# A change to a kernel

A Trainium2 kernel in raw Bass. Each change is traced through the code before it is run; then its result is given, and at the end why.

## The inputs

From the reference program:

~~~python
kernel_name = 'mk_adaln_d1_jaxref_r4_9f3fa3'
~~~

The reference program's inputs, by name, type and shape:

~~~text
L0_attn_x: float32 [1, 4096, 256]
L0_attn_mem: float32 [64, 256]
L0_attn_wq: float32 [256, 256]
L0_attn_wk: float32 [256, 256]
L0_attn_wv: float32 [256, 256]
L0_attn_wo: float32 [256, 256]
L0_attn_w1: float32 [1024, 256]
L0_attn_b1: float32 [1024]
L0_attn_w2: float32 [256, 1024]
L0_attn_b2: float32 [256]
L0_attn_lin1: float32 [256, 256]
L0_attn_lin2: float32 [256, 256]
L0_attn_alpha: float32 []
L0_attn_theta: float32 []
L0_ffn_wg: float32 [64, 256]
L0_ffn_shared_w1: float32 [1536, 256]
L0_ffn_shared_w2: float32 [256, 768]
L0_ffn_expert_w1: float32 [64, 1536, 256]
L0_ffn_expert_w2: float32 [64, 256, 768]
L0_c: float32 [1, 256]
L0_wmod: float32 [256, 1536]
~~~

## The kernel

This version passes the check below. Parts that the changes do not touch are left out, as marked.

~~~python
import math
from contextlib import ExitStack
import concourse.bass as bass
from concourse import mybir
F32 = mybir.dt.float32
F32R = mybir.dt.float32r
BF16 = mybir.dt.bfloat16
I32 = mybir.dt.int32
U32 = mybir.dt.uint32
ALU = mybir.AluOpType
ACT = mybir.ActivationFunctionType
AX = mybir.AxisListType.X
P = 128
D = 256
DC = D // P
HID = 1024
# ... lines 17 to 20 left out
TOKENS = 4096
TILES = TOKENS // P
CH = 512
TPC = CH // P
CHUNKS = TOKENS // CH
# ... lines 26 to 28 left out
FFN = 768
FC = FFN // P
# ... lines 31 to 38 left out
def wait_past(engine, sem, value):
    if isinstance(value, int) and value <= 0:
        return
    engine.wait_ge(sem, value)
# ... lines 43 to 45 left out
def flat(a):
    names = "abcd"[:len(a.shape) - 1]
    return a.rearrange(f"p {' '.join(names)} -> p ({' '.join(names)})")
def mm_split(nc, out, w, x, first, last):
    pairs = ((w[0], x[0]), (w[0], x[1]), (w[1], x[0]))
    for i, (a, b) in enumerate(pairs):
        ins = nc.tensor.matmul(out, a, b, start=first and i == 0, stop=last and i == 2, skip_group_check=True)
    return ins
# ... lines 54 to 79 left out
    def sb(where, name, shape, dt=F32):
        return where.enter_context(nc.sbuf_tensor(name, shape, dt))
# ... lines 82 to 90 left out
        "b2c": sb(inner, "b2c", [P, DC]),
    }
def cut(pair, *at):
    return tuple(t[at] for t in pair)
def memory_stage(nc, T, buf, psum, S):
    with ExitStack() as ctx:
        def sb(name, shape, dt=F32):
            return ctx.enter_context(nc.sbuf_tensor("a_" + name, shape, dt))
        def split(name, shape):
            return sb(name + "_high", shape, F32R), sb(name + "_low", shape, F32R)
        w1T, w2T, mod, ident, b1c, b2c = (buf[k] for k in ("w1T", "w2T", "mod", "ident", "b1c", "b2c"))
# ... lines 102 to 121 left out
        om, dz, zb, sg = (buf["early"][:, p * HID:(p + 1) * HID] for p in range(4))
# ... lines 123 to 131 left out
        xTs = split("xT", [P, DC, P])
# ... lines 133 to 145 left out
        swaT = sb("swaT", [P, DC, P])
# ... lines 147 to 153 left out
        with ExitStack() as at_first:
            raw = [at_first.enter_context(nc.sbuf_tensor(f"a_raw{i}", [P, HID], F32))[:] for i in range(8)]
# ... lines 156 to 164 left out
        def bank(b, n=CH):
            return psum[b][:, 0:n]
# ... lines 167 to 169 left out
        def mm(out, lhsT, rhs, first, last):
            return nc.tensor.matmul(out, lhsT, rhs, start=first, stop=last, skip_group_check=True)
# ... lines 172 to 189 left out
        def _(sp):
# ... lines 191 to 224 left out
            def keep_swaT(n):
                if known(n, 1):
                    sp.wait_ge(S("swaT"), n + 1)
                    sp.dma_start(T["swaT"][bass.ds((n - 1) * P, P), :], flat(swaT[:])).then_inc(S("swaT_out"), 16)
# ... lines 229 to 262 left out
            sp.wait_ge(S("om"), LAST + 1)
# ... lines 264 to 271 left out
        def _(pool):
# ... lines 273 to 303 left out
            pool.iota(slot_id[:, 1:2], pattern=[[0, 1]], base=TOKENS + P, channel_multiplier=1).then_inc(S("slot_id"), 1)
# ... lines 305 to 315 left out
            def body(n, q, pairs):
# ... lines 317 to 325 left out
                pool.tensor_tensor(prob[:], prob[:], prec[:].unsqueeze(2).to_broadcast([P, HEADS, 2 * P]),
                                   ALU.mult).then_inc(S("prob"), 1)
                pool.wait_ge(S("sg"), n + 1)
                if known(n, 1):
                    wait_past(pool, S("hT_mm"), 2 * n)
                    wait_past(pool, S("h_low"), n)
                    pool.tensor_tensor(h[:], zb[:], sg[:], ALU.mult).then_inc(S("h"), 1)
                pool.wait_ge(S("om"), n + 1)
                pool.wait_ge(S("h"), n + 1)
                pool.tensor_tensor(om[:], h[:], om[:], ALU.mult).then_inc(S("h_om"), 1)
                pool.wait_ge(S("h_om"), n + 1)
                wait_past(pool, S("dz"), 2 * n)
                pool.tensor_tensor(gp[:], om[:], sg[:], ALU.add).then_inc(S("gp"), 1)
# ... lines 339 to 354 left out
        def _(act):
            act.wait_ge(S("cond_in"), 16)
            act.activation(cond_s[:], cond[:], ACT.Sigmoid).then_inc(S("cond_s"), 1)
            def weight_high(name, raw, high):
                act.wait_ge(S(name), 16)
                act.copy(high, raw).then_inc(S("w_high"), 1)
            def turned(n):
# ... lines 362 to 364 left out
                act.copy(flat(xT[:]), bank(6, D)).then_inc(S("xT"), 1)
                wait_past(act, S("z_mm"), 2 * n)
                act.copy(flat(xTs[0][:]), bank(6, D)).then_inc(S("xT_high"), 1)
            def normalise(n, p, loads):
                act.wait_ge(S(f"x_in{p}"), loads * 16)
                m = n - 1
                act.activation(psum[6][:, D:2 * D], x_in[p][:], ACT.Identity, scale=rstd[:, bass.ds(m, 1)],
                               bias=offset[:, bass.ds(m, 1)]).then_inc(S("xn"), 1)
            def error_high(m, pm):
                act.wait_ge(S("e"), m + 1)
                wait_past(act, S("dW_mm"), 4 * m - 4 - 4 * pm)
                act.copy(es[pm][0][:], e[:]).then_inc(S("e_high"), 1)
                act.wait_ge(S("eT_mm"), m + 1)
                wait_past(act, S("dh_mm"), 2 * m)
                act.copy(flat(eT[0][:]), bank(2, D)).then_inc(S("eT_high"), 1)
                wait_past(act, S("swaT_out"), (m - 1) * 16)
                act.copy(flat(swaT[:]), psum[2][:, D:2 * D]).then_inc(S("swaT"), 1)
            def dz_high(m, pm):
# ... lines 383 to 386 left out
                elif not known(m, 2):
                    act.wait_ge(S("stats"), CHUNKS)
# ... lines 389 to 392 left out
            def body(n, q, pairs):
# ... lines 394 to 405 left out
                if known(n, 1):
                    act.wait_ge(S("v_mm"), n + 1)
                    wait_past(act, S("o_mm"), n)
                    act.copy(v[:, p, :], bank(1, D)).then_inc(S("v"), 1)
# ... lines 410 to 412 left out
                act.copy(xms[q][0][:], xm[:]).then_inc(S("xm_high"), 1)
# ... lines 414 to 422 left out
                if not known(n, 1):
                    act.wait_ge(S("v_mm"), n + 1)
                    act.copy(v[:, p, :], bank(1, D)).then_inc(S("v"), 1)
# ... lines 426 to 428 left out
                act.activation(om[:], zb[:], ACT.Sigmoid, scale=-1.0).then_inc(S("om"), 1)
# ... lines 430 to 438 left out
                act.copy(flat(probT[:, 2:4, :, :]), bank(2)).then_inc(S("probT_hi"), 1)
                for g in range(2):
                    act.wait_ge(S("hT_mm"), 2 * n + g + 1)
                    wait_past(act, S("pred_mm"), n)
                    act.copy(flat(hT[0][:, 4 * g:4 * g + 4, :]), bank(3 + g)).then_inc(S("hT_high"), 1)
# ... lines 444 to 451 left out
                act.copy(hsp[p][0][:], h[:]).then_inc(S("h_high"), 1)
# ... lines 453 to 455 left out
                act.copy(swa[:], psum[7][:, D:2 * D]).then_inc(S("swa"), 1)
# ... lines 457 to 469 left out
            for g in range(4):
                if g == 2:
                    for k in range(DC):
                        act.wait_ge(S("w1_new"), k + 1)
                        act.copy(w1T[0][:, k, :], dW1T[:, k, :]).then_inc(S("w_high"), 1)
                act.wait_ge(S("w2T_mm"), g + 1)
                act.copy(flat(w2T[0][:, 2 * g:2 * g + 2, :]), bank(g)).then_inc(S("w_high"), 1)
        @block.vector
        def _(dve):
# ... lines 479 to 491 left out
            dve.tensor_tensor(cond_s[:], cond_s[:], cond[:], ALU.mult).then_inc(S("cond_silu"), 1)
# ... lines 493 to 500 left out
            def deviations(call, chunks):
# ... lines 502 to 504 left out
                dve.scalar_tensor_tensor(out=offset[:, cols], in0=moments[:, cols, 0], scalar=-1.0, in1=rstd[:, cols],
                                         op0=ALU.mult, op1=ALU.mult).then_inc(S("offset"), 1)
            def modulate(n):
                dve.wait_ge(S("xn"), n)
                xn = psum[6][:, D:2 * D]
                dve.tensor_tensor(xn, xn, mod[:, 1, :], ALU.mult).then_inc(S("xm_scaled"), 1)
# ... lines 511 to 519 left out
            def error_low(m, pm):
# ... lines 521 to 525 left out
                dve.wait_ge(S("swaT"), m + 1)
                dve.tensor_tensor(flat(eT[1][:]), bank(2, D), flat(eT[0][:]).bitcast(F32), ALU.subtract)\
                   .then_inc(S("eT_low"), 1)
            def grad_z(m):
# ... lines 530 to 533 left out
                for g in range(2):
                    dve.wait_ge(S("dh_mm"), 2 * m + g + 1)
                    dve.tensor_tensor(dz[:, g * CH:(g + 1) * CH], bank((7, 0)[g]), gp[:, g * CH:(g + 1) * CH],
                                      ALU.mult).then_inc(S("dz"), 1)
# ... lines 538 to 549 left out
            def body(n, q, pairs):
# ... lines 551 to 574 left out
                dve.tensor_scalar(npeak[:], peak[:], -1.0, None, ALU.mult).then_inc(S("npeak"), 1)
# ... lines 576 to 578 left out
                for g in range(2):
                    dve.wait_ge(S("z_mm"), 2 * n + g + 1)
                    wait_past(dve, S("h"), n)
                    wait_past(dve, S("om"), n)
# ... lines 583 to 592 left out
                if first:
# ... lines 594 to 597 left out
                    dve.tensor_tensor(h[:], zb[:], sg[:], ALU.mult).then_inc(S("h"), 1)
# ... lines 599 to 656 left out
            dve.tensor_scalar(step[:], theta[:], -1.0, None, ALU.mult).then_inc(S("rates"), 1)
# ... lines 658 to 664 left out
            for k in range(DC):
                dve.wait_ge(S("w2_kept"), k + 1)
                dve.scalar_tensor_tensor(out=dW2[:, k, :], in0=dW2[:, k, :], scalar=step[:, 0:1],
                                         in1=w2_again[k], op0=ALU.mult, op1=ALU.add).then_inc(S("w2_new"), 1)
            gather_dW(LAST + 1, dW1T, (5, 6, 7, 0))
            for k in range(DC):
                dve.wait_ge(S("dW"), 4 * LAST + 6 + 2 * k)
                dve.wait_ge(S("w1_kept"), k + 1)
                dve.scalar_tensor_tensor(out=dW1T[:, k, :], in0=dW1T[:, k, :], scalar=step[:, 0:1],
                                         in1=w1_again[k], op0=ALU.mult, op1=ALU.add).then_inc(S("w1_new"), 1)
            dve.wait_ge(S("db_mm"), 1)
            dve.tensor_scalar(db[:], bank(4, HC + DC), step[:, 0:1], None, ALU.mult).then_inc(S("db"), 1)
# ... lines 677 to 679 left out
            dve.scalar_tensor_tensor(out=b2c[:], in0=b2c[:], scalar=keep[:, 0:1], in1=db[:, HC:HC + DC],
                                     op0=ALU.mult, op1=ALU.add).then_inc(S("b_new"), 1)
# ... lines 682 to 693 left out
        def _(pe):
# ... lines 695 to 738 left out
            def gradient_w1(b, tiles, banks):
                pe.wait_ge(S("xm_low"), b - 1 + len(tiles))
                pe.wait_ge(S("dz_low"), 2 * (b - 1 + len(tiles)))
                for j in range(4):
                    yield j
                    for t, at in enumerate(tiles):
                        ins = mm_split(nc, bank(banks[j]),
                                       cut(xms[at], slice(None), slice((j // 2) * P, (j // 2 + 1) * P)),
                                       cut(dzs[t], slice(None), slice((j % 2) * CH, (j % 2 + 1) * CH)),
# ... lines 748 to 761 left out
            def values(n):
# ... lines 763 to 766 left out
                for k in range(DC):
                    ins = mm_split(nc, bank(1, D), cut(xTs, slice(None), k, slice(None)),
                                   cut(wv, slice(None), k, slice(None)), k == 0, k == DC - 1)
                ins.then_inc(S("v_mm"), 1)
            def hidden_layer(n, g, ks):
                for k in ks:
                    ins = mm_split(nc, bank(5 + g), cut(xTs, slice(None), k, slice(None)),
                                   cut(w1T, slice(None), k, slice(g * CH, (g + 1) * CH)), k == 0, k == DC - 1)
                if ks[-1] == DC - 1:
                    ins.then_inc(S("z_mm"), 1)
            def body(n, q, pairs):
# ... lines 778 to 782 left out
                for j in range(4):
                    for k in range(DC):
                        ins = mm(psum[0][:, j * P:(j + 1) * P], wqk[:, j // 2, k, (j % 2) * P:(j % 2 + 1) * P],
# ... lines 786 to 796 left out
                for c in range(DC):
                    for i, (left, right) in enumerate(((0, 0), (0, 1), (1, 0))):
                        for b in range(2):
                            rows = slice(b * DH, (b + 1) * DH)
                            ins = mm(psum[3 + b][:, c * D:(c + 1) * D], qT[left][rows, c, :], kT[right][rows, c, :, :],
# ... lines 802 to 843 left out
                for c in range(DC):
                    for t in range(2):
                        for b in range(2):
                            hd = 2 * c + b
                            ins = mm(psum[5][b * DH:(b + 1) * DH, c * P:(c + 1) * P],
# ... lines 849 to 853 left out
                for k in range(HC):
# ... lines 855 to 858 left out
                    ins = mm_split(nc, bank(7, D), cut(hT, slice(None), k, slice(None)),
                                   cut(w2T, slice(None), k, slice(None)), k == 0, k == HC - 1)
# ... lines 861 to 864 left out
                for k in range(DC):
                    ins = mm(psum[7][:, D:2 * D], oT[:, k, :], woT[:, k, :], k == 0, k == DC - 1)
# ... lines 867 to 884 left out
            for j in range(HC):
                mm(psum[4][:, j:j + 1], dz_sum[:, j * P:(j + 1) * P], ones[:, 0:1], True, True)
            for j in range(DC):
                ins = mm(psum[4][:, HC + j:HC + j + 1], e_sum[:, j * P:(j + 1) * P], ones[:, 0:1], True, True)
# ... lines 889 to 896 left out
def token_stage(nc, T, buf, psum, S):
    with ExitStack() as ctx:
        def sb(name, shape, dt=F32):
            return ctx.enter_context(nc.sbuf_tensor("b_" + name, shape, dt))
# ... lines 901 to 907 stand in the diff
        before = sb("before", [P, P], BF16)
        every = sb("every", [P, P], BF16)
        slot_base = sb("slot_base", [P, E])
# ... lines 911 to 913 left out
        xTs = split("xT", [P, TPC, D])
        swaT = sb("swaT", [P, TPC, D])
        hidden = buf["early"][:].rearrange("p (j n) -> p j n", j=HC)
        h2 = split("h2", [P, HC, CH])
        om = sb("om", [P, TPC, D])
        g1 = sb("g1", [P, TPC, D])
        g2 = sb("g2", [P, TPC, D])
        x = sb("x", [P, TPC, D])
        x2 = sb("x2", [P, TPC, D])
# ... lines 923 to 926 left out
        hm = sb("hm", [P, TPC, D])
        hT = sb("hT", [P, DC, CH])
        hTs = split("hT", [P, DC, CH])
# ... lines 930 to 946 left out
        def bank(b, n=CH):
            return psum[b][:, 0:n]
        def mm(out, lhsT, rhs, first, last):
            return nc.tensor.matmul(out, lhsT, rhs, start=first, stop=last, skip_group_check=True)
        def wide(a, n):
            return a.unsqueeze(2).to_broadcast([P, TPC, n])
        def rows_of(a):
# ... lines 954 to 961 stand in the diff
        s1_raw, at = [], 0
        for t in (row, buf["last_row"], hT):
            n = min(math.prod(t.shape[1:]), DC * 2 * FFN - at)
            s1_raw.append((slice(at, at + n), flat(t[:])[:, 0:n]))
            at += n
        s2_raw = hidden[:, 0:FC // 2, :].rearrange("p j n -> p (j n)")
        base = g2
        x_rows = T["x"].rearrange("(c t p) d -> p (c t) d", p=P, t=TPC)
        xT_tiles = T["xT"].rearrange("(c t p) d -> p (c t) d", p=P, t=TPC)
        swaT_tiles = T["swaT"].rearrange("(c t p) d -> p (c t) d", p=P, t=TPC)
# ... lines 972 to 978 left out
        def _(sp):
            def tiles(c):
                return bass.ds(c * TPC, TPC)
            def load_xT(c):
# ... lines 983 to 989 stand in the diff
                sp.dma_start(x[:], x_rows[:, tiles(c), :]).then_inc(S("x_in"), 16)
            def store(c):
# ... lines 992 to 1012 stand in the diff
            store(CHUNKS - 2)
            load(CHUNKS - 1)
            store(CHUNKS - 1)
            sp.wait_ge(S("gT_low"), CHUNKS * FC)
            sp.dma_start(buf["early"][:, 0:DC * 2 * FFN], T["e1T"][0].rearrange("p k f -> p (k f)"))\
              .then_inc(S("w1_first"), 16)
            sp.wait_ge(S("row_out"), (CHUNKS - 1) * LIST)
            sp.wait_ge(S("level0"), 16 * TPC)
            sp.dma_start(first_rows(buf), slot_rows(T, 0)).then_inc(S("x_first"), 16)
            sp.wait_ge(S("base_out"), 16 * (CHUNKS - 1))
# ... lines 1023 to 1025 left out
        def _(pool):
# ... lines 1027 to 1030 left out
            pool.affine_select(out=before[:], in_=before[:], compare_op=ALU.is_gt, fill=0.0, base=0,
                               pattern=[[1, P]], channel_multiplier=-1)
            pool.iota(slot_base[:], pattern=[[-CAP, E]], base=E * CAP, channel_multiplier=0,
                      allow_small_or_imprecise_dtypes=True)
            pool.iota(token[:], pattern=[[P, TPC]], base=0, channel_multiplier=1).then_inc(S("route_const"), 1)
            def tokens(c, row):
                if not isinstance(c, int) or c > 1:
# ... lines 1038 to 1051 left out
            with pool.Fori(2, CHUNKS) as c:
                tokens(c, row)
                scatter(c, row, index, range(TOPK), lambda k: S("row_out"))
            tokens(CHUNKS, buf["last_row"])
            scatter(CHUNKS, buf["last_row"], buf["last_index"], range(HELD), lambda k: S(f"level{k}"))
            pool.wait_ge(S("row_out"), (CHUNKS - 1) * LIST)
# ... lines 1058 to 1060 left out
        def _(act):
            def late(c):
                for g in range(2):
                    act.wait_ge(S("hT_mm"), 2 * c - 1 + g)
# ... lines 1065 to 1070 stand in the diff
            def copy_rows(c, hm, row):
                wait_past(act, S("row_out"), (c - 1) * LIST)
                act.copy(row[:, :, 0:D], hm[:]).then_inc(S("row_x"), 1)
            def late_shared(c, banks):
                def high(j):
                    act.wait_ge(S("gT"), (c - 1) * FC + j + 1)
                    act.copy(gTs[0][:, j, :], gT[:, j, :]).then_inc(S("gT_high"), 1)
                for j in range(FC):
                    act.wait_ge(S("sh_mm"), (c - 1) * 2 * FC + 2 * j + 1)
                    wait_past(act, S("gT"), (c - 1) * FC + max(j - 1, 0))
                    act.activation(sil[j % 2], bank(banks[2 * j]), ACT.Silu).then_inc(S("sil"), 1)
                    if j > 0:
                        high(j - 1)
                high(FC - 1)
# ... lines 1085 to 1093 stand in the diff
                        act.activation(hidden[:, j, :], bank(BANK_Z[j]), ACT.Silu, bias=b1c[:, j:j + 1])\
                           .then_inc(S("h2"), 1)
                    if j > 0:
                        act.wait_ge(S("h2"), c * HC + j)
                        wait_past(act, S("om_mm"), 2 * c)
                        act.copy(h2[0][:, j - 1, :], hidden[:, j - 1, :]).then_inc(S("h2_high"), 1)
                if after:
                    late(c)
                if not after:
# ... lines 1103 to 1113 stand in the diff
                        if g == 1:
# ... lines 1115 to 1122 stand in the diff
            act.copy(flat(s2T[0][:]), s2_raw).then_inc(S("s2_high"), 1)
            act.wait_ge(S("s2_low"), 1)
            body(1, True, True)
            with act.Fori(2, CHUNKS - 1) as c:
                body(c, True, True)
            body(CHUNKS - 1, True, False)
            late(CHUNKS)
            act.copy(buf["last_row"][:, :, 0:D], hm_last[:]).then_inc(S("row_x"), 1)
            late_shared(CHUNKS, BANK_END)
        @block.vector
        def _(dve):
            def clamps():
                dve.tensor_scalar(mod[:, 4, :], mod[:, 4, :], 1.0, None, ALU.add)
                clamp = g1
                for j, g in enumerate((2, 5)):
                    dve.scalar_tensor_tensor(out=clamp[:, j, :], in0=mod[:, g, :], scalar=-1.0, in1=mod[:, g, :],
                                             op0=ALU.mult, op1=ALU.max).then_inc(S("clamped"), 1)
                    dve.wait_ge(S("clamped"), 3 * j + 1)
                    dve.tensor_scalar(clamp[:, j, :], clamp[:, j, :], 0.25, None, ALU.max)
                    dve.tensor_scalar(mod[:, g, :], mod[:, g, :], 0.0, 2.0, ALU.is_ge, ALU.mult)\
                       .then_inc(S("clamped"), 1)
                    dve.wait_ge(S("clamped"), 3 * j + 2)
                    dve.scalar_tensor_tensor(out=mod[:, g, :], in0=mod[:, g, :], scalar=-1.0, in1=clamp[:, j, :],
                                             op0=ALU.add, op1=ALU.mult).then_inc(S("clamped"), 1)
                dve.wait_ge(S("clamped"), 6)
            dve.wait_ge(S("route_const"), 1)
            def low(out, raw, high):
                return dve.tensor_tensor(out, raw, high.bitcast(F32), ALU.subtract)
            def x_low(c):
                dve.wait_ge(S("xT_high"), c + 1)
                low(xTs[1][:], xT[:], xTs[0][:]).then_inc(S("xT_low"), 1)
            def h2_low(c):
                for g in range(4):
                    dve.wait_ge(S("h2_high"), c * HC + 2 * g + 2)
                    part = slice(2 * g, 2 * g + 2)
                    low(flat(h2[1][:, part, :]), flat(hidden[:, part, :]), flat(h2[0][:, part, :]))\
                        .then_inc(S("h2_low"), 1)
            def route(c, row):
# ... lines 1161 to 1166 left out
                low(flat(hTs[1][:]), flat(hT[:]), flat(hTs[0][:])).then_inc(S("hT_low"), 1)
# ... lines 1168 to 1172 left out
                dve.tensor_tensor(gate[:], gate[:], wide(grec[:], E), ALU.mult).then_inc(S("gate"), 1)
# ... lines 1174 to 1191 left out
                dve.tensor_tensor(row[:, :, D:D + E], gate[:], wide(wrec[:], E), ALU.mult).then_inc(S("weight"), 1)
            def slots_of(c, index):
# ... lines 1194 to 1201 left out
                dve.scalar_tensor_tensor(out=fits[:], in0=rank[:], scalar=float(CAP), in1=chosen[:],
                                         op0=ALU.is_lt, op1=ALU.mult)
# ... lines 1204 to 1206 left out
                dve.tensor_tensor(slot[:], slot[:], fits[:], ALU.mult).then_inc(S("slot"), 1)
                wait_apart(dve, S("slot"), c, S("passed_dve"))
                for t in range(TPC):
                    ins = dve.max(slot8[:, t, :], slot[:, t, :])
                ins.then_inc(S("slot8"), 1)
                dve.wait_ge(S("slot8"), c)
# ... lines 1213 to 1221 stand in the diff
                dve.tensor_tensor(g1[:], g1[:], g2[:], ALU.add).then_inc(S("merged"), 1)
            def gT_low(c, j):
                dve.wait_ge(S("gT_high"), (c - 1) * FC + j + 1)
                low(gTs[1][:, j, :], gT[:, j, :], gTs[0][:, j, :]).then_inc(S("gT_low"), 1)
            def shared(c, banks):
                for j in range(FC):
                    dve.wait_ge(S("sil"), (c - 1) * FC + j + 1)
                    dve.wait_ge(S("sh_mm"), (c - 1) * 2 * FC + 2 * j + 2)
                    wait_past(dve, S("so_mm"), (c - 1) * 2)
                    dve.tensor_tensor(gT[:, j, :], bank(banks[2 * j + 1]), sil[j % 2], ALU.mult)\
                       .then_inc(S("gT"), 1)
# ... lines 1233 to 1241 stand in the diff
                    dve.tensor_tensor(base[:, 2 * g:2 * g + 2, :], bank(6 + g).rearrange("p (t d) -> p t d", t=2),
                                      mod[:, 5, :].unsqueeze(1).to_broadcast([P, 2, D]), ALU.mult)\
                       .then_inc(S("base_raw"), 1)
                    dve.wait_ge(S("base_raw"), 2 * c - 1 + g)
                    dve.tensor_tensor(base[:, 2 * g:2 * g + 2, :], base[:, 2 * g:2 * g + 2, :],
                                      x2[:, 2 * g:2 * g + 2, :], ALU.add).then_inc(S("base"), 1)
            def residual(c, x2, hm, last):
                dve.wait_ge(S("x_in"), 16 * (c + 1))
                for g in range(2):
                    dve.wait_ge(S("mT_mm"), 2 * c + g + 1)
                    if g == 0 and not last:
                        wait_past(dve, S("base"), 2 * c)
                    dve.tensor_tensor(x2[:, 2 * g:2 * g + 2, :], bank(2 + g).rearrange("p (t d) -> p t d", t=2),
                                      mod[:, 2, :].unsqueeze(1).to_broadcast([P, 2, D]), ALU.mult)\
                       .then_inc(S("x2_raw"), 1)
                dve.wait_ge(S("x2_raw"), 2 * c + 2)
                dve.tensor_tensor(x2[:], x2[:], x[:], ALU.add).then_inc(S("x2"), 1)
                dve.wait_ge(S("x2"), c + 1)
                for t in range(TPC):
                    ins = dve.bn_stats(stats[:, t, :], x2[:, t, :])
# ... lines 1262 to 1271 left out
                for t in range(TPC):
                    ins = dve.tensor_scalar(hm[:, t, :], x2[:, t, :], moments[:, t, 0:1], rstd[:, t:t + 1],
                                            ALU.subtract, ALU.mult)
                ins.then_inc(S("hn"), 1)
                dve.wait_ge(S("hn"), c + 1)
                dve.tensor_tensor(hm[:], hm[:], rows_of(mod[:, 4, :]), ALU.mult).then_inc(S("hscaled"), 1)
# ... lines 1278 to 1283 stand in the diff
                for m in range(DC):
                    dve.wait_ge(S("om_mm"), 2 * c + m + 1)
# ... lines 1286 to 1291 stand in the diff
                    shared(c, BANK_SH)
                elif not after:
                    for i, (cols, raw) in enumerate(s1_raw):
                        dve.wait_ge(S("s1_high"), i + 1)
                        low(s1_flat[1][:, cols], raw, s1_flat[0][:, cols]).then_inc(S("s1_low"), 1)
                merge(c)
                if not after:
                    dve.wait_ge(S("s2_high"), 1)
                    low(flat(s2T[1][:]), s2_raw, flat(s2T[0][:])).then_inc(S("s2_low"), 1)
                if more:
# ... lines 1302 to 1308 stand in the diff
                    shared(c, BANK_SH)
            clamps()
            x_low(0)
            body(0, False, True)
            body(1, True, True)
            with dve.Fori(2, CHUNKS - 1) as c:
                body(c, True, True)
            body(CHUNKS - 1, True, False)
            route(CHUNKS, buf["last_row"])
            base_rows(CHUNKS - 1, CHUNKS, x2)
            slots_of(CHUNKS, buf["last_index"])
            shared(CHUNKS, BANK_END)
            base_rows(CHUNKS, CHUNKS, x2_last, last_base(buf))
        @block.tensor
        def _(pe):
            def turn(out, src):
                return nc.tensor.transpose(out, src, ident[:])
            def turn_rows(c, hm):
                pe.wait_ge(S("hm"), c)
                for g in range(2):
                    for b in range(4):
                        k, t = b // 2, 2 * g + b % 2
                        ins = turn(psum[g][:, b * P:(b + 1) * P], hm[:, t, k * P:(k + 1) * P])
                    ins.then_inc(S("hT_mm"), 1)
            def gates(c):
                pe.wait_ge(S("hT"), 2 * c)
                for t in range(TPC):
                    for k in range(DC):
                        ins = mm(psum[2][:, t * E:(t + 1) * E], hT[:, k, t * P:(t + 1) * P], wgT[:, k, :],
                                 k == 0, k == DC - 1)
                ins.then_inc(S("gate_mm"), 1)
            def ranks(c):
                pe.wait_ge(S("chosen"), c)
                flat = chosen_b[:].rearrange("p t e -> p (t e)")
                mm(psum[1][:, 0:TPC * E], every[:], flat, True, True)
                mm(psum[1][:, D:D + TPC * E], before[:], flat, True, True).then_inc(S("rank_mm"), 1)
            def shared_up(c, banks, step):
                for i in range(2 * FC):
                    j, part = i // 2, i % 2
                    step(i)
                    if i >= 8:
                        pe.wait_ge(S("gT"), (c - 1) * FC + (i - 8) // 2 + 1)
                    col = (FC + j if part == 0 else j) * P
                    for k in range(DC):
                        ins = mm_split(nc, bank(banks[i]), cut(s1T, slice(None), k, slice(col, col + P)),
                                       cut(hTs, slice(None), k, slice(None)), k == 0, k == DC - 1)
                    ins.then_inc(S("sh_mm"), 1)
            def shared_down(c):
                for g in range(2):
                    for t in range(2):
                        for k in range(FC):
                            if g == 0 and t == 0:
                                pe.wait_ge(S("gT_low"), (c - 1) * FC + max(k, 2) + 1)
                            ins = mm_split(nc, psum[6 + g][:, t * D:(t + 1) * D],
                                           cut(gTs, slice(None), k, slice((2 * g + t) * P, (2 * g + t + 1) * P)),
                                           cut(s2T, slice(None), k, slice(None)), k == 0, k == FC - 1)
                    ins.then_inc(S("so_mm"), 1)
            def routed(c):
                pe.wait_ge(S("lg"), c)
                pe.wait_ge(S("hT_low"), c)
            def amid(c, i):
# ... lines 1370 to 1376 stand in the diff
                    pe.wait_ge(S("carry"), c * TPC)
            def after_merge(c, i):
                amid(c, i)
                if i < 2:
                    pe.wait_ge(S("x2_raw"), 2 * c + i + 1)
            def at_end(c, i):
                if i == 0:
                    routed(c)
                if i == 5:
                    pe.wait_ge(S("carry"), c * TPC)
                if i == 6:
# ... lines 1388 to 1394 stand in the diff
                for j in range(HC):
                    if j in (2, 3):
                        wait_past(pe, S("x2_raw"), 2 * c - 3 + j)
                    if j == 6 and after:
                        wait_past(pe, S("base_raw"), 2 * c - 2)
                    for k in range(DC):
                        ins = mm_split(nc, bank(BANK_Z[j]), cut(w1T, slice(None), k, slice(j * P, (j + 1) * P)),
# ... lines 1402 to 1409 stand in the diff
                    turn_rows(c, hm)
                pe.wait_ge(S("h2"), c * HC + 7)
                gate_of_attention(c, 1)
                if after:
                    gates(c)
                pe.wait_ge(S("h2"), c * HC + 5)
                for m in range(DC):
                    for k in range(HC):
                        if m == 0 and k % 2 == 0:
                            pe.wait_ge(S("h2_low"), c * 4 + k // 2 + 1)
                        ins = mm_split(nc, bank(3 + m), cut(w2T, slice(None), k, slice(m * P, (m + 1) * P)),
                                       cut(h2, slice(None), k, slice(None)), k == 0, k == HC - 1)
                    ins.then_inc(S("om_mm"), 1)
# ... lines 1423 to 1431 stand in the diff
                    shared_up(c, BANK_SH, lambda i: amid(c, i))
                    shared_down(c)
                if last:
                    pe.wait_ge(S("lg"), c)
                pe.wait_ge(S("merged"), c + 1)
                for g in range(2):
                    for b in range(4):
                        t, k = 2 * g + b // 2, b % 2
                        ins = turn(psum[2 + g][:, b * P:(b + 1) * P], g1[:, t, k * P:(k + 1) * P])
# ... lines 1441 to 1448 left out
            with pe.Fori(2, CHUNKS - 1) as c:
                body(c, True)
            body(CHUNKS - 1, True, last=True)
            pe.wait_ge(S("gT"), (CHUNKS - 2) * FC + 4)
            turn_rows(CHUNKS, hm_last)
            pe.wait_ge(S("gT"), (CHUNKS - 2) * FC + 5)
            gates(CHUNKS)
            shared_down(CHUNKS - 1)
            ranks(CHUNKS)
            shared_up(CHUNKS, BANK_END, lambda i: at_end(CHUNKS, i))
            shared_down(CHUNKS)
# ... lines 1460 to 1471 left out
def expert_stage(nc, T, buf, psum, S):
    with ExitStack() as ctx:
        def sb(name, shape, dt=F32):
            return ctx.enter_context(nc.sbuf_tensor("c_" + name, shape, dt))
        mod, ident = buf["mod"], buf["ident"]
        w1 = [buf["early"][:, 0:DC * 2 * FFN].rearrange("p (k f) -> p k f", k=DC), sb("w1_1", [P, DC, 2 * FFN])]
        w2 = [sb(f"w2_{p}", [P, FC, D]) for p in range(2)]
        x = [first_rows(buf)] + [sb(f"x{q}", [HALF, 2, ROW])[:] for q in range(1, 4)]
        xT = [sb(f"xT{p}", [P, DC, CAP]) for p in range(2)]
        sil = sb("sil", [P, FC, CAP])
        gT = [sb(f"gT{p}", [P, FC, CAP]) for p in range(2)]
        yT = sb("yT", [P, DC, CAP])
        y = sb("y", [HALF, 2, D])
        H = FC // 2
        Y_BANK = (5, 7)
        def mm(out, lhsT, rhs, first, last):
            return nc.tensor.matmul(out, lhsT, rhs, start=first, stop=last, skip_group_check=True)
        def experts(eng, step, between=None):
            for n in range(4):
                step(n, n, 1, n // 2 + 1)
            if between:
                between()
# ... lines 1494 to 1498 left out
        def _(sp):
# ... lines 1500 to 1503 left out
            def step(n, q, rows_in, weights_in):
                p = q % 2
                wait_past(sp, S("added"), (n - 3) * 32)
                if isinstance(n, int) and n >= HELD:
                    sp.wait_ge(S(f"level{n}"), 16 * TPC)
                if not isinstance(n, int) or n >= 1:
# ... lines 1510 to 1522 left out
        def _(act):
            def y_cols(n):
                for m in range(DC):
                    act.wait_ge(S("y_mm"), n + 1)
                    wait_past(act, S("yR_mm"), n)
                    ins = act.copy(yT[:, m, :], psum[Y_BANK[m]][:, 0:CAP])
                ins.then_inc(S("yT"), 1)
            def step(n, q, rows_in, weights_in):
# ... lines 1531 to 1533 left out
                act.copy(flat(xT[p][:]), psum[0][:, 0:DC * CAP]).then_inc(S("xT"), 1)
                if not isinstance(n, int) or n >= 1:
# ... lines 1536 to 1544 left out
        def _(dve):
            def y_rows(n, q):
                dve.wait_ge(S("yR_mm"), n + 1)
                wait_past(dve, S("added"), n * 32)
                for h in range(2):
                    ins = dve.scalar_tensor_tensor(out=y[:, h, :], in0=psum[6][0:HALF, h * D:(h + 1) * D],
                                                   scalar=x[q][:, h, bass.ds(D + n, 1)], in1=mod[0:HALF, 5, :],
                                                   op0=ALU.mult, op1=ALU.mult)
                ins.then_inc(S("y"), 1)
            def step(n, q, rows_in, weights_in):
                p = q % 2
                for g in range(2):
# ... lines 1557 to 1559 left out
                    dve.tensor_tensor(flat(gT[p][:, g * H:(g + 1) * H, :]), psum[2 + 2 * g][:, 0:H * CAP],
                                      flat(sil[:, g * H:(g + 1) * H, :]), ALU.mult).then_inc(S("gT"), 1)
                if not isinstance(n, int) or n >= 1:
# ... lines 1563 to 1647 left out
def kernel(**inputs):
# ... lines 1649 to 1652 left out
    def split(w):
        k, n = w.shape
        return np.ascontiguousarray(w.reshape(k // P, P, n).transpose(1, 0, 2))
# ... lines 1656 to 1682 left out
    T = {k: nc.dram_tensor("in_" + k, v.shape, mybir.dt.from_np(v.dtype), kind="ExternalInput").ap()
         for k, v in arrays.items()}
    T["out"] = nc.dram_tensor("out_rows", (TOKENS + CAP, D), F32, kind="ExternalOutput").ap()
    T["xT"] = nc.dram_tensor("xT_tiles", (TOKENS, D), F32, kind="Internal").ap()
    T["swaT"] = nc.dram_tensor("swaT_tiles", (TOKENS, D), F32, kind="Internal").ap()
# ... lines 1688 to 1691 left out
~~~

## The check

Each version is built for the chip and then run in the instruction-level simulator with its race detector on. The run must end, and the outputs must be finite and agree with the reference within bounds. A version can fail by a data race, a semaphore race, a deadlock, NaN or inf, wrong values, a read of memory that it has not written, or a refusal by the build. The simulator fills memory that was never written with NaN and refuses most reads of bytes that still belong to an earlier tile.

## Change 1, to the kernel above

~~~diff
--- before.py
+++ after.py
@@ -901,7 +901,7 @@
         def split(name, shape):
             return sb(name + "_high", shape, F32R), sb(name + "_low", shape, F32R)
         w1T, w2T, mod, ident, b1c, b2c = (buf[k] for k in ("w1T", "w2T", "mod", "ident", "b1c", "b2c"))
-        linT = sb("linT", [P, 2, DC, D])
+        linT = split("linT", [P, 2, DC, D])
         wgT = sb("wgT", [P, DC, E])
         s1T = split("s1T", [P, DC, 2 * FFN])
         s2T = split("s2T", [P, FC, D])
@@ -954,8 +954,11 @@
             return a.unsqueeze(1).to_broadcast([P, TPC, D])
         def block_of(a, k):
             return a[:, :, k * P:(k + 1) * P]
+        def by_chunk(a):
+            return flat(a[:]).rearrange("p (t n) -> p t n", t=TPC)
         def by_tile(a):
             return a.rearrange("p (t n) -> p t n", t=TPC)
+        oms, swaTs, lin_raw = xTs, hTs, flat(x2[:])
         gT, sil, gTs = hidden, [hidden[:, FC + p, :] for p in range(2)], h2
         x2_last, hm_last = xT, swaT
         s1_flat = [flat(t[:]) for t in s1T]
@@ -983,7 +986,7 @@
                 wait_past(sp, S("xT_low"), c)
                 sp.dma_start(xT[:], xT_tiles[:, tiles(c), :]).then_inc(S("xT_in"), 16)
             def load_swaT(c):
-                wait_past(sp, S("parts"), c)
+                wait_past(sp, S("swaT_used"), c)
                 sp.dma_start(swaT[:], swaT_tiles[:, tiles(c), :]).then_inc(S("swaT_in"), 16)
             def load(c):
                 wait_past(sp, S("x2"), c)
@@ -992,21 +995,21 @@
                 sp.wait_ge(S("base"), 2 * c)
                 sp.dma_start(out_rows[:, tiles(c - 1), :], base[:]).then_inc(S("base_out"), 16)
             load_xT(0)
+            sp.dma_start(lin_raw, T["linT"].rearrange("p a k n -> p (a k n)")).then_inc(S("lin_in"), 16)
+            load_swaT(0)
             for cols, raw in s1_raw:
                 sp.dma_start(raw, T["s1T"].rearrange("p k n -> p (k n)")[:, cols]).then_inc(S("s1_in"), 16)
-            load_swaT(0)
-            sp.dma_start(linT[:], T["linT"]).then_inc(S("lin_in"), 16)
             sp.dma_start(wgT[:], T["wgT"]).then_inc(S("wg_in"), 16)
             load(0)
             load_xT(1)
             sp.wait_ge(S("h2_low"), 4)
             sp.dma_start(s2_raw, T["s2T"].rearrange("p k n -> p (k n)")).then_inc(S("s2_in"), 16)
+            load_swaT(1)
             load_xT(2)
-            load_swaT(1)
             load(1)
             with sp.Fori(1, CHUNKS - 2) as c:
+                load_swaT(c + 1)
                 load_xT(c + 2)
-                load_swaT(c + 1)
                 store(c)
                 load(c + 1)
             load_swaT(CHUNKS - 1)
@@ -1065,6 +1068,7 @@
                     act.copy(hT[:, :, g * D:(g + 1) * D],
                              bank(g).rearrange("p (k t) -> p k t", k=DC)).then_inc(S("hT"), 1)
                 act.wait_ge(S("hT"), 2 * c)
+                wait_past(act, S("lin_mm"), min(4 * c + 2, 4 * CHUNKS) if isinstance(c, int) else 4 * c + 2)
                 act.copy(flat(hTs[0][:]), flat(hT[:])).then_inc(S("hT_high"), 1)
                 act.wait_ge(S("lg"), c)
                 act.activation(gate[:], lg[:], ACT.Exp).then_inc(S("gate_exp"), 1)
@@ -1085,9 +1089,19 @@
             def x_high(c):
                 act.wait_ge(S("xT_in"), 16 * (c + 1))
                 wait_past(act, S("z_mm"), c * HC)
+                wait_past(act, S("lin_mm"), c * 4)
                 act.copy(xTs[0][:], xT[:]).then_inc(S("xT_high"), 1)
+            def swa_high(c):
+                act.wait_ge(S("swaT_in"), 16 * (c + 1))
+                wait_past(act, S("sh_mm"), c * 2 * FC - 2 * FC)
+                act.copy(flat(swaTs[0][:]), flat(swaT[:])).then_inc(S("swa_high"), 1)
             def body(c, after, more):
                 for j in range(HC + 1):
+                    if not after and j == 2:
+                        act.wait_ge(S("lin_in"), 16)
+                        act.copy(flat(linT[0][:]), lin_raw).then_inc(S("lin_high"), 1)
+                    if not after and j == 4:
+                        swa_high(c)
                     if j < HC:
                         act.wait_ge(S("z_mm"), c * HC + j + 1)
                         wait_past(act, S("so_mm"), 2 * (c - 1))
@@ -1103,11 +1117,13 @@
                     act.wait_ge(S("s1_in"), 16 * len(s1_raw))
                     for cols, raw in s1_raw:
                         act.copy(s1_flat[0][:, cols], raw).then_inc(S("s1_high"), 1)
-                if more:
-                    x_high(c + 1)
                 if after:
                     copy_rows(c, hm, row)
                 for g, (dst, banks) in enumerate(((g1, (5, 6)), (g2, (7, 0)))):
+                    if g == 1:
+                        for m in range(DC):
+                            act.wait_ge(S("om"), 2 * c + m + 1)
+                            act.copy(block_of(oms[0], m), block_of(om, m)).then_inc(S("om_high"), 1)
                     for m in range(DC):
                         act.wait_ge(S("lin_mm"), c * 4 + 2 * g + m + 1)
                         wait_past(act, S("mT_mm"), 2 * c)
@@ -1115,8 +1131,12 @@
                             wait_past(act, S("base_out"), (c - 1) * 16)
                         act.activation(block_of(dst, m), by_tile(bank(banks[m])), ACT.Sigmoid)\
                            .then_inc(S("gated"), 1)
+                if more:
+                    x_high(c + 1)
                 if after:
                     late_shared(c, BANK_SH)
+                if more:
+                    swa_high(c + 1)
             x_high(0)
             body(0, False, True)
             act.wait_ge(S("s2_in"), 16)
@@ -1213,9 +1233,12 @@
                 if index is not buf["last_index"]:
                     wait_past(dve, S("row_out"), (c - 1) * LIST)
                 dve.tensor_scalar(index[:], slot8[:], -1.0, float(E * CAP), ALU.mult, ALU.add).then_inc(S("index"), 1)
+            def swa_low(c):
+                dve.wait_ge(S("swa_high"), c + 1)
+                low(flat(swaTs[1][:]), flat(swaT[:]), flat(swaTs[0][:])).then_inc(S("swa_low"), 1)
             def merge(c):
                 dve.wait_ge(S("gated"), 4 * c + 2)
-                dve.tensor_tensor(g1[:], g1[:], swaT[:], ALU.mult)
+                dve.tensor_tensor(g1[:], g1[:], swaT[:], ALU.mult).then_inc(S("swaT_used"), 1)
                 dve.wait_ge(S("gated"), 4 * c + 4)
                 dve.tensor_tensor(g2[:], g2[:], om[:], ALU.mult).then_inc(S("parts"), 1)
                 dve.wait_ge(S("parts"), c + 1)
@@ -1233,9 +1256,11 @@
                     if j > 0:
                         gT_low(c, j - 1)
                 gT_low(c, FC - 1)
-            def base_rows(c, merges, x2, base=base):
+            def base_rows(c, merges, x2, base=base, between=None):
                 dve.wait_ge(S("merged"), merges)
                 for g in range(2):
+                    if g == 1 and between:
+                        between()
                     dve.wait_ge(S("so_mm"), 2 * c - 1 + g)
                     if not isinstance(c, int) or c < CHUNKS:
                         wait_past(dve, S("base_out"), (c - 1) * 16)
@@ -1278,6 +1303,10 @@
                 dve.wait_ge(S("hscaled"), c + 1)
                 dve.tensor_tensor(hm[:], hm[:], rows_of(mod[:, 3, :]), ALU.add).then_inc(S("hm"), 1)
             def body(c, after, more):
+                if not after:
+                    dve.wait_ge(S("lin_high"), 1)
+                    low(flat(linT[1][:]), lin_raw, flat(linT[0][:])).then_inc(S("lin_low"), 1)
+                    swa_low(c)
                 h2_low(c)
                 if after:
                     route(c, row)
@@ -1286,6 +1315,9 @@
                     wait_past(dve, S("parts"), c)
                     dve.tensor_scalar(block_of(om, m), by_tile(bank(3 + m)), b2c[:, m:m + 1], None, ALU.add)\
                        .then_inc(S("om"), 1)
+                    dve.wait_ge(S("om"), 2 * c + m + 1)
+                    dve.wait_ge(S("om_high"), 2 * c + m + 1)
+                    low(block_of(oms[1], m), block_of(om, m), block_of(oms[0], m)).then_inc(S("om_low"), 1)
                 if after:
                     slots_of(c, index)
                 if after and more:
@@ -1302,7 +1334,9 @@
                     x_low(c + 1)
                 if more:
                     if after:
-                        base_rows(c, c + 1, x2)
+                        base_rows(c, c + 1, x2, between=lambda: swa_low(c + 1))
+                    else:
+                        swa_low(c + 1)
                     residual(c, x2, hm, False)
                 else:
                     residual(c, x2_last, hm_last, True)
@@ -1370,7 +1404,7 @@
                 if i == 0:
                     routed(c)
                 if i == 1:
-                    pe.wait_ge(S("om"), 2 * c + 2)
+                    pe.wait_ge(S("om_low"), 2 * c + 2)
                 if i in (3, 4, 5, 6):
                     pe.wait_ge(S("gated"), 4 * c + i - 2)
                 if i == 7:
@@ -1388,7 +1422,8 @@
                     pe.wait_ge(S("base_raw"), 2 * c - 2)
             def gate_of_attention(c, m):
                 for k in range(DC):
-                    ins = mm(bank(5 + m), linT[:, 0, k, m * P:(m + 1) * P], block_of(swaT, k), k == 0, k == DC - 1)
+                    ins = mm_split(nc, bank(5 + m), cut(linT, slice(None), 0, k, slice(m * P, (m + 1) * P)),
+                                   [block_of(by_chunk(a), k) for a in swaTs], k == 0, k == DC - 1)
                 ins.then_inc(S("lin_mm"), 1)
             def body(c, after, last=False):
                 pe.wait_ge(S("xT_low"), c + 1)
@@ -1402,8 +1437,8 @@
                                        [block_of(a, k) for a in xTs], k == 0, k == DC - 1)
                     ins.then_inc(S("z_mm"), 1)
                 if not after:
-                    pe.wait_ge(S("lin_in"), 16)
-                pe.wait_ge(S("swaT_in"), 16 * (c + 1))
+                    pe.wait_ge(S("lin_low"), 1)
+                pe.wait_ge(S("swa_low"), c + 1)
                 pe.wait_ge(S("h2"), c * HC + 6)
                 gate_of_attention(c, 0)
                 if after:
@@ -1423,9 +1458,10 @@
                 if after:
                     ranks(c)
                 for k in range(DC):
-                    pe.wait_ge(S("om"), 2 * c + k + 1)
+                    pe.wait_ge(S("om_low"), 2 * c + k + 1)
                     for m in range(DC):
-                        ins = mm(bank((7, 0)[m]), linT[:, 1, k, m * P:(m + 1) * P], block_of(om, k), k == 0, k == DC - 1)
+                        ins = mm_split(nc, bank((7, 0)[m]), cut(linT, slice(None), 1, k, slice(m * P, (m + 1) * P)),
+                                       [block_of(a, k) for a in oms], k == 0, k == DC - 1)
                         if k == DC - 1:
                             ins.then_inc(S("lin_mm"), 1)
                 if after and not last:
~~~

### Trace

1. Hunks in order.
- `linT` becomes a high/low F32R pair, 4 KiB more per partition.
- Aliases: `oms` = `xTs`, `swaTs` = `hTs`, `lin_raw` = flat `x2`; new helper `by_chunk`.
- SP: `load_swaT` waits `swaT_used` instead of `parts`; `linT` is loaded into `lin_raw`; the `load_swaT` and `load_xT` calls swap order.
- ACT: `late` and `x_high` gain `lin_mm` waits; new `swa_high`, `lin_high` and `om_high` copies; `x_high(c + 1)` moves behind the sigmoid loops.
- DVE: `swa_low`, `lin_low`, `om_low`; `swaT_used` on the first merge multiply; `between` in `base_rows`.
- PE: both attention gates use `mm_split`, waiting on `lin_low`, `swa_low`, `om_low`.

2. Shapes. `lin_raw` holds TPC*D = 4*256 = 1024 floats, and `linT` has 2*DC*D = 1024. `flat` on four dims uses three names, which is enough. `swaTs` is [P, 2, 512]; `by_chunk` gives [P, 4, 256], the layout `flat(swaT[:])` was copied in, so `block_of` picks the same columns as the old `block_of(swaT, k)`. `oms` is [P, 4, 256], like `om`. Each moving operand has 512 columns, one bank as the Trainium skill requires. Closed.

3. Space. Large visible items: w1T and w2T 32768 bytes, early 16384, s1T 24576, s2T 12288, linT 8192, h2 32768, xTs and hTs 16384, om/g1/g2/x/x2 20480, xT/swaT/hm/hT 16384. These make 180224; mod adds 6144. Row buffers and small tiles are partly unseen. The Trainium skill gives about 208 KiB usable, 212992 bytes. No full total can be formed, but nothing printed is near an overflow.

4. Does `lin_raw` in `x2` get overwritten too early? DMA adds `lin_in` 16; ACT at j == 2 waits for it, copies high; DVE waits `lin_high` 1, writes low. The first `x2` write is `residual(0)`, behind `mT_mm`, itself behind `merged`, `gated`, `lin_mm` and PE's `lin_low` wait. `load(0)` fills `x`, not `x2`; `clamps` uses `g1`. Closed.

5. Start-up order. ACT reaches j == 2 after z_mm 2 and j == 4 after z_mm 4. PE's z groups of chunk 0 need `xT_low` 1; `x_low(0)` precedes the new DVE waits. The `x2_raw` waits at c = 0 are -1 and 0, which vanish. `h2_low(0)` sits behind `swa_low(0)`, but ACT's h2 copies do not need it. `load_swaT(0)` waits on nothing. No cycle.

6. `hTs` holding swaT: can `late(c)` overwrite it before PE has read it? For chunk c the two groups of `gate_of_attention` bring `lin_mm` to 4c+1 and 4c+2. `late` waits 4c+2: 6 at c = 1, 18 at c = 4, 30 at c = 7. At c = 8 it is min(34, 32) = 32, the final count of eight chunks. PE issues `gate_of_attention(c, 1)` before `gates(c)`, whose `hT` copies ACT makes before that wait. No deadlock.

7. The other direction: `swa_high(c + 1)` overwrites hT halves. Its wait is (c+1)*12 - 12 = 12c, the count after `shared_up(c)`. For `swa_high(1)` it is 0, but `hTs` then holds swaT(0), and ACT has already waited for `lin_mm` 4 in body(0)'s loops. The low half follows `swa_high`. DVE's hT low also reads `hTs[0]`; PE waits `hT_low` in `routed` before those matmuls. The wait line in front of that low is left out.

8. `oms` in `xTs`: may z matmuls still be reading? `om_high` waits `om` 2c+m+1, which follows `om_mm`, issued on PE behind all z groups. The Trainium skill states that MATMULs complete in program order. DVE writes `oms[1]` only after `om_high`. `x_high(c + 1)` waits `lin_mm` 4(c+1), hence after every gate matmul reading `oms`, and `x_low` follows `xT_high`. Both directions close.

9. `om` and `swaT` reuse. The next `om` write is later on DVE; ACT's read is covered because DVE waited `om_high`. `load_swaT(c + 1)` waits `swaT_used` c+1, incremented by the multiply reading `swaT`; `swa_high` and `swa_low` of chunk c precede it through `lin_mm` and `gated`. `hm_last` still takes `swaT` in `residual(7)`, behind `parts` 8 and `merged`.

10. Is there a cycle between ACT and DVE around `om`? DVE computes `om` m = 0, waits `om_high` 2c+1. ACT reaches that copy after `late`, `copy_rows` and the g = 0 sigmoids. `late` needs `lg` from `route`, which precedes `om` on DVE; the sigmoids need `lin_mm` 4c+2, already issued. `slots_of` and `ranks` do not gate `om`. PE then waits `om_low` 2c+1, 2c+2. Closed.

11. Late cycle: in `base_rows(c)`, DVE waits `swa_high(c + 1)` before its g = 1 half. ACT gets there after `x_high(c + 1)` and `late_shared(c)`. `late_shared` needs `gT`, made by `shared(c)` before `merge`. `swa_high` needs `swaT_in` 16(c+2). At SP's trip c the first call is `load_swaT(c + 1)`, waiting `swaT_used` c+1 from `merge(c)`, already done; the call before it, `load(c)`, needs only x2 >= c. At c = 1: `swaT_used` 2, `swaT_in` 48. At c = 6, after the loop, `load_swaT(7)` waits 7 and gives 128, the wait of `swa_high(7)`. Closed.

12. Does `x_high(c + 1)` before `late_shared` block? `xT_in` 16(c+2) comes from `load_xT(c + 1)`, needing `xT_low` c+1 from body(c-1) and `swaT_used` c. At c = 1 that is `load_xT(2)` behind `load_swaT(1)`, both released in body(0). Had the swapped SP order stayed old, `load_swaT(c+1)` would wait on `x_low(c+1)`, also before `base_rows`. Body(0): DVE merges, waits `s2_high`; ACT first runs `swa_high(1)`, released by `merge(0)`, then the s2 copy. No cycle.

13. Last chunk: `more` is false, so no `swa_high(8)`. `base_rows(7)` runs with `between=None`. PE's `shared_up(7)` meets the `om_low` 16 wait, which 2*8 increments reach. Counts agree.

14. PSUM and accumulation. The attention gates use banks 5, 6, then 7, 0, one group each; `first` only at k == 0, i == 0, so `first_mm` clears no other open group. `amid` holds the reuse of banks 3 and 4 by `om_low` 2c+2, which follows `om`. Three split products replace the F32 one, the scheme already used for z, so values stay close.

15. Semaphores: each new name has one incrementing engine. DMA counts on `swaT_in` and `xT_in` have one load in flight at a time, by `swaT_used` and `xT_low`. Seven more names are needed; the allocation behind `S` is left out.

16. Nothing found fails. The riskiest access is `swa_high` and `late` sharing `hTs`; `wait_past(act, S("sh_mm"), c * 2 * FC - 2 * FC)` and the new `lin_mm` wait in `late` close it. A pass is forecast, with left-out space and semaphore totals the remaining doubt.

Verdict before the run: it passes the check (chance of passing: 87 in 100).

### Result

The version passed the check. It also gave the right result on a Trainium2 chip.

## Why change 1 passed

A near version failed with a data race:

~~~text
PsumBankConflict: PSUM bank conflict (core 0): Activation READ(bank3) and the earlier DVE READ(bank3) both use PSUM bank 3, partitions 0-31, and nothing orders them: the earlier instruction is DVE instruction #1260 and engine Activation is only synchronized with DVE instructions through #1259.
[cut]
~~~

From that version to this one:

~~~diff
--- before.py
+++ after.py
@@ -959,5 +959,5 @@
         def by_tile(a):
             return a.rearrange("p (t n) -> p t n", t=TPC)
-        oms, swaTs, lin_raw = xTs, hTs, flat(hm[:])
+        oms, swaTs, lin_raw = xTs, hTs, flat(x2[:])
         gT, sil, gTs = hidden, [hidden[:, FC + p, :] for p in range(2)], h2
         x2_last, hm_last = xT, swaT
@@ -1005,10 +1005,10 @@
             sp.wait_ge(S("h2_low"), 4)
             sp.dma_start(s2_raw, T["s2T"].rearrange("p k n -> p (k n)")).then_inc(S("s2_in"), 16)
+            load_swaT(1)
             load_xT(2)
-            load_swaT(1)
             load(1)
             with sp.Fori(1, CHUNKS - 2) as c:
+                load_swaT(c + 1)
                 load_xT(c + 2)
-                load_swaT(c + 1)
                 store(c)
                 load(c + 1)
@@ -1123,7 +1123,6 @@
                     if g == 1:
                         for m in range(DC):
-                            act.wait_ge(S("om_mm"), 2 * c + m + 1)
-                            act.activation(block_of(oms[0], m), by_tile(bank(3 + m)), ACT.Identity, bias=b2c[:, m:m + 1])\
-                               .then_inc(S("om_high"), 1)
+                            act.wait_ge(S("om"), 2 * c + m + 1)
+                            act.copy(block_of(oms[0], m), block_of(om, m)).then_inc(S("om_high"), 1)
                     for m in range(DC):
                         act.wait_ge(S("lin_mm"), c * 4 + 2 * g + m + 1)
~~~

The easiest place to break was the high half of `oms`. PE needs `om` split into two parts, and `om` is drained from banks 3 and 4 by DVE: `dve.tensor_scalar(block_of(om, m), by_tile(bank(3 + m)), b2c[:, m:m + 1], None, ALU.add)`.

In the near version ACT built the high part from the same bank. Its activation read `by_tile(bank(3 + m))` after only `act.wait_ge(S("om_mm"), 2 * c + m + 1)`. DVE's drain is released by that same `om_mm` count, so nothing ordered the two reads. The message names an Activation READ and a DVE READ of bank 3, with ACT synchronized only through #1259 while the DVE read is #1260. That read is likely the `om` drain at m = 0.

The present lines are `act.wait_ge(S("om"), 2 * c + m + 1)` and `act.copy(block_of(oms[0], m), block_of(om, m))`. The copy starts after DVE's drain has completed and reads SBUF, so ACT no longer touches banks 3 and 4 here.

The deciding rule is in the message and the Trainium skill: two engines on one bank and quadrant conflict, reads against reads included. The near version on a chip: not run.

The near diff also changes `lin_raw` and the SP load order; its message does not speak of those.

The trace in hindsight. The forecast was right. No wait or count that the trace gives for this version is found false. Step 12's aside on the old SP order misleads, because it looks only at `base_rows`. At start-up the old order puts `load_swaT(1)` behind `load_xT(2)`, which waits for `x_low(1)`. On DVE `x_low(1)` stands behind the `s2_high` wait, and ACT makes that copy only after `swa_high(1)`, which needs `load_swaT(1)`. By the printed waits that is a cycle, so the swap of the SP calls is needed. Step 8 came nearest to the deciding line: `om_high` waits `om` 2c+m+1. It used that wait only for the reuse of `oms`, and step 14 asked about bank reuse by PE, not about ACT against DVE on banks 3 and 4, so the risk shown by the near version was never put as a question. Recounts hold: 4c+2 is 30 at c = 7, the cap is 32, `sh_mm` is 12c, `swaT_in` ends at 128, and the seven new names are right. Step 3's total, step 7's `hT` low, step 14's shared banks and step 15's allocation rested on left-out lines; the pass settles space and the semaphore total for this version.

To carry over. When a second engine is added to derive a copy of a matmul result that another engine already drains, check that, if it reads the bank too, one of the two reads waits on the other rather than both only on the matmul, since two unordered reads of one PSUM bank and quadrant conflict; if it reads the drained SBUF copy, check that it is ordered behind the drain that writes that copy.
